# A change to a kernel

A Trainium2 kernel in raw Bass. Each change is traced through the code before it is run; then its result is given, and at the end why.

## The inputs

From the reference program:

~~~python
kernel_name = 'mk_macaron_d1_jaxref_r8_d8ef2b'
_drawn_inputs = setup_inputs
def setup_inputs(seed: int=0):
    np.random.seed(seed)
    _w = jnp.asarray
    def _L0_attn_setup():
        import jax, jax.numpy as jnp
        import numpy as np
        D_MODEL = 128
        N_HEADS = 16
        D_HEAD = D_MODEL // N_HEADS
        BATCH = 2
        SEQ = 256
        key = jax.random.key(seed)
        ks = jax.random.split(key, 5)
        s = 1.0 / np.sqrt(D_MODEL)
        return {'x': jax.random.normal(ks[0], (BATCH, SEQ, D_MODEL), dtype=jnp.float32), 'W_qkv': jax.random.normal(ks[1], (3 * D_MODEL, D_MODEL), dtype=jnp.float32) * s, 'b_qkv': jax.random.normal(ks[2], (3 * D_MODEL,), dtype=jnp.float32) * 0.01, 'W_out': jax.random.normal(ks[3], (D_MODEL, D_MODEL), dtype=jnp.float32) * s, 'b_out': jax.random.normal(ks[4], (D_MODEL,), dtype=jnp.float32) * 0.01}
    _L0_attn_in = _L0_attn_setup()
    def _L0_ffn_setup():
        import jax, jax.numpy as jnp
        import numpy as np
        B, S, D = (2, 256, 128)
        H, E, P, K = (8, 8, 128, 2)
        SCALE = 1.0 / np.sqrt(P)
        def _get_sel_gate(x, w, route_scale):
            logits = jnp.einsum('bsd,ed->bse', x, w).astype(jnp.float32)
            raw = logits.reshape(x.shape[0], x.shape[1], H, E)
            probs = jax.nn.sigmoid(raw)
            vals, idx = jax.lax.top_k(probs, K)
            vals = vals / jnp.clip(vals.sum(-1, keepdims=True), 1e-09)
            vals = vals * route_scale
            gate = (jax.nn.one_hot(idx, E, dtype=vals.dtype) * vals[..., None]).sum(-2)
            return gate
        key = jax.random.key(seed)
        ks = jax.random.split(key, 8)
        std = 1.0 / np.sqrt(D)
        return {'x': jax.random.normal(ks[0], (B, S, D), jnp.float32), 'q_w': jax.random.normal(ks[1], (H * P, D), jnp.float32) * std, 'k_w': jax.random.normal(ks[2], (H * P, D), jnp.float32) * std, 'v_w': jax.random.normal(ks[3], (H * E, D, P), jnp.float32) * std, 'o_w': jax.random.normal(ks[4], (H * E, P, D), jnp.float32) * (1.0 / np.sqrt(H * P)), 'sel_v_w': jax.random.normal(ks[5], (H * E, D), jnp.float32) * std, 'sel_o_w': jax.random.normal(ks[6], (H * E, D), jnp.float32) * std, 'route_scale': jnp.ones((1,), jnp.float32)}
    _L0_ffn_in = _L0_ffn_setup()
    _d = {'L0_attn_x': _L0_attn_in['x'], 'L0_attn_W_qkv': _L0_attn_in['W_qkv'], 'L0_attn_b_qkv': _L0_attn_in['b_qkv'], 'L0_attn_W_out': _L0_attn_in['W_out'], 'L0_attn_b_out': _L0_attn_in['b_out'], 'L0_ffn_q_w': _L0_ffn_in['q_w'], 'L0_ffn_k_w': _L0_ffn_in['k_w'], 'L0_ffn_v_w': _L0_ffn_in['v_w'], 'L0_ffn_o_w': _L0_ffn_in['o_w'], 'L0_ffn_sel_v_w': _L0_ffn_in['sel_v_w'], 'L0_ffn_sel_o_w': _L0_ffn_in['sel_o_w'], 'L0_ffn_route_scale': _L0_ffn_in['route_scale']}
    _x0 = _d['L0_attn_x']
    _d['L0_attn_x'] = jax.random.normal(jax.random.fold_in(jax.random.key(seed), 1), (4, 512, 128), dtype=_x0.dtype)
    del _x0
    return _d
def setup_inputs(seed=0):
    import zlib
    import numpy as np
    out = dict(_drawn_inputs(seed))
    spreads = {}
    factors = {'L0_attn_b_qkv': 5.929, 'L0_attn_b_out': 5.428}
    for name, (base, spread) in spreads.items():
        noise = np.random.default_rng([zlib.crc32(name.encode()), seed]).standard_normal(out[name].shape)
        drawn = base * np.exp(spread * noise) if base else spread * noise
        out[name] = jnp.asarray(drawn.astype(out[name].dtype))
    for name, factor in factors.items():
        out[name] = (out[name] * factor).astype(out[name].dtype)
    return out
~~~

## The kernel

This version passes the check below. Parts that the changes do not touch are left out, as marked.

~~~python
from contextlib import ExitStack
import numpy as np
import concourse.bass as bass
from concourse import mybir
F32 = mybir.dt.float32
F32R = mybir.dt.float32r
ALU = mybir.AluOpType
ACT = mybir.ActivationFunctionType
AX = mybir.AxisListType
B, S, D = 4, 512, 128
P = 128
QT = S // P
H, E = 8, 8
HE = H * E
G = 4
NH, DH = 16, 8
NG, GH = 4, 4
R = 32
LN_EPS = 1e-5
FFN_SCALE = 1.0 / float(np.sqrt(P))
MHA_SCALE = 1.0 / float(np.sqrt(DH))
UNITS = H * QT
MU = NG * QT * GH
class Chain:
    def __init__(self, eng, sem):
        self.eng, self.sem, self.done, self.base = eng, sem, 0, 0
    def then(self, ins):
        ins.then_inc(self.sem, 1)
        self.done += 1
        return ins
    def settle(self):
        self.eng.wait_ge(self.sem, self.base + self.done)
    def link(self, ins):
        self.then(ins)
        self.settle()
    def enter(self, i, per):
        self.before, self.per = self.done + 0, per
        self.base, self.done = i * per + self.before, 0
    def leave(self, trips):
        assert self.done == self.per, (self.done, self.per)
        self.base, self.done = 0, self.before + trips * self.per
def macaron_kernel(nc, x, W_qkv, b_qkv, W_out, b_out, q_w, k_w, v_w, o_w, sel_v_w, sel_o_w, route_scale, out):
    ctx = ExitStack()
    with ctx:
        def sb(name, shape, dt=F32, at=ctx):
            return at.enter_context(nc.sbuf_tensor(name, shape, dt))
        def sem(name):
            return ctx.enter_context(nc.semaphore(name))
        xs = sb("xs", [P, B * QT, D])
        wv = sb("wv", [P, 2, HE, P], F32R)
        wo = sb("wo", [P, 2, HE, D], F32R)
# ... lines 52 to 66 left out
        xn = sb("xn", [P, QT, D])
        cnt = sb("cnt", [P, QT * 2 * H, E])
        cmp_ = sb("cmp", [P, QT * 2 * H, E])
        gsum = sb("gsum", [P, QT * 2 * H])
# ... lines 71 to 77 left out
        xhl = sb("xhl", [D, 2, S], F32R)
# ... lines 79 to 86 left out
            chl = sb("chl", [P, 2, S], F32R, base)
# ... lines 88 to 117 left out
        bank = [ctx.enter_context(nc.psum_tensor(f"bank{i}", [P, 512], F32)) for i in range(8)]
        gb = bank[0:4]
# ... lines 120 to 153 left out
        pt_act = sem("pt_act")
        pt_dve = sem("pt_dve")
        av_mm = sem("av_mm")
# ... lines 157 to 159 left out
        v0_mm = sem("v0_mm")
        v1_mm = sem("v1_mm")
        o0_mm = sem("o0_mm")
        o1_mm = sem("o1_mm")
        v_act = sem("v_act")
        v_dve = sem("v_dve")
        o_act = sem("o_act")
        o_dve = sem("o_dve")
        v_fold = sem("v_fold")
        o_acc = sem("o_acc")
        x_ffn = sem("x_ffn")
# ... lines 171 to 195 left out
        SMALL = 9 * 16
        block = ctx.enter_context(nc.Block())
        @block.sync
        def _(sp):
# ... lines 200 to 215 left out
            with sp.Fori(0, B) as b:
                sp.wait_ge(x_ffn, b + (B + 2))
                sp.dma_start(out_v[:, bass.ts(b, QT), :], xs[:, bass.ts(b, QT), :]).then_inc(stored, 16)
            sp.wait_ge(stored, 16 * B)
        @block.tensor
        def _(pe):
            mm, tr = nc.tensor.matmul, nc.tensor.transpose
            def split3(o, hi, lo, rhi, rlo):
                mm(o, hi, rhi, start=True, stop=False)
                mm(o, hi, rlo, start=False, stop=False)
                return mm(o, lo, rhi, start=False, stop=True)
            def prep_transpose(n, free):
                pe.wait_ge(xn_ready, n + 1)
                free()
                for k in range(QT):
                    last = tr(qc[:, k * P:(k + 1) * P], xn[:, k, :], ident[:])
                last.then_inc(xt_mm, 1)
            def prep_logits(n):
                pe.wait_ge(xt_ready, n + 1)
                for k in range(QT):
                    last = mm(qc[:, k * P:(k + 1) * P], xT[:, k * P:(k + 1) * P], selT[:], start=True, stop=True)
                last.then_inc(lg_mm, 1)
# ... lines 238 to 257 left out
            def ffn_stage(f, b):
                n = 4 * f + b
                t = 8 * f + b
                q, s_, u = 8 * n, UNITS * n, UNITS * n
                def query(h):
                    pe.wait_ge(c_lo, q + h - 1) if h >= 2 else None
                    split3(qc[:], mh[:, 0, h, :], mh[:, 1, h, :], xhl[:, 0, :], xhl[:, 1, :]).then_inc(q_mm, 1)
                def score(h, k):
                    i = QT * h + k
                    if k == 0:
                        pe.wait_ge(q_lo, q + h + 1)
                    if i >= 2:
                        pe.wait_ge(s_exp, s_ + i - 1)
                    c = slice(k * P, (k + 1) * P)
                    split3(sbk[i % 2][:], qhl[:, 0, c], qhl[:, 1, c], xhl[:, 0, :], xhl[:, 1, :]).then_inc(s_mm, 1)
                def values(h, k):
                    i = QT * h + k
                    c = slice(k * P, (k + 1) * P)
                    for half, (done, free) in enumerate(((v0_mm, v_act), (v1_mm, v_dve))):
                        if i >= 1:
                            pe.wait_ge(free, u + i)
                        e = slice(h * E + half * G, h * E + (half + 1) * G)
                        split3(gb[half][:], xhl[:, 0, c], xhl[:, 1, c], wv[:, 0, e, :], wv[:, 1, e, :]).then_inc(done, 1)
                def transposes(h, k):
                    i = QT * h + k
                    pe.wait_ge(s_exp, s_ + i + 1)
                    if i >= 1:
                        pe.wait_ge((pt_act, pt_dve)[(i - 1) % 2], 16 * n + (i - 1) // 2 + 1)
                    for c in range(QT):
                        last = tr(tb[:, c * P:(c + 1) * P], pp[:, i % 2, c * P:(c + 1) * P], ident[:])
                    last.then_inc(t_mm, 1)
                def context(h):
                    pe.wait_ge(pt_act, 16 * n + 2 * h + 2)
                    pe.wait_ge(pt_dve, 16 * n + 2 * h + 2)
                    pe.wait_ge(v_fold, u + QT * (h + 1))
                    if h < H - 1:
                        pe.wait_ge(q_lo, q + h + 2)
                    for c in range(QT):
                        last = mm(qc[:], vv[:, h % 2, c, :], pt[:, c, :], start=(c == 0), stop=(c == QT - 1))
                    last.then_inc(av_mm, 1)
                def outputs(h, k):
                    i = QT * h + k
                    c = slice(k * P, (k + 1) * P)
                    if k == 0:
                        pe.wait_ge(c_lo, q + h + 1)
                    if i == 0:
                        pe.wait_ge(x_ffn, n + 1)
                    for half, (done, free) in enumerate(((o0_mm, o_act), (o1_mm, o_dve))):
                        if i >= 1:
                            pe.wait_ge(free, u + i)
                        e = slice(h * E + half * G, h * E + (half + 1) * G)
                        split3(gb[2 + half][:], chl[:, 0, c], chl[:, 1, c], wo[:, 0, e, :], wo[:, 1, e, :]).then_inc(done, 1)
                pe.wait_ge(prep_done, t + 1)
                if f == 1:
                    pe.wait_ge(x_mha, B + 1)
                query(0)
                for k in range(QT):
                    values(0, k)
                for h in range(H):
                    for k in range(QT):
                        score(h, k)
                        if h < H - 1:
                            if k == QT - 1:
                                query(h + 1)
                            values(h + 1, k)
                        if k >= 1:
                            transposes(h, k - 1)
                        if h >= 1:
                            outputs(h - 1, k)
                        if (h, k) == (3, 0):
                            prep_transpose(t + 1, lambda: pe.wait_ge(c_lo, q + 3))
                        if (h, k) == (3, 2):
                            prep_logits(t + 1)
                            pe.wait_ge(lg_exp, t + 2)
                    transposes(h, QT - 1)
                    context(h)
                for k in range(QT):
                    outputs(H - 1, k)
            def mha_stage(b):
                t = B + b
                m = MU * b
                def stack(g):
                    for c, w in enumerate((wqs, wks)):
                        n = 2 * g + c
                        if n >= 1:
                            pe.wait_ge(qkf_ready, 2 * NG * b + n)
                        mm(qc[:], w[:, g, :], xT[:], start=True, stop=True).then_inc(qk_mm, 1)
                def score(i):
                    g, k, j = i // (QT * GH), i // GH % QT, i % GH
                    if i % (QT * GH) == 0:
                        pe.wait_ge(qk_ready, 2 * NG * b + 2 * g + 2)
                    if i >= GH:
                        pe.wait_ge(m_exp, m + i - GH + 1)
                    r = slice(R * j, R * j + R)
                    mm(bank[j][:], qk[r, g % 2, 0, k * P:(k + 1) * P], qk[r, g % 2, 1, :],
                       start=True, stop=True).then_inc(ms_mm, 1)
                def transposes(i):
                    pe.wait_ge(m_exp, m + i + 1)
                    if i >= 2:
                        pe.wait_ge((mpt_act, mpt_dve)[i % 2], MU // 2 * b + i // 2)
                    for c in range(QT):
                        last = tr(sbk[i % 2][:, c * P:(c + 1) * P], pm[:, i % GH, c * P:(c + 1) * P], ident[:])
                    last.then_inc(mt_mm, 1)
                def context(g, k):
                    a = QT * g + k
                    pe.wait_ge(mpt_act, MU // 2 * b + GH // 2 * (a + 1))
                    pe.wait_ge(mpt_dve, MU // 2 * b + GH // 2 * (a + 1))
                    if k == 0 and g == 0:
                        pe.wait_ge(vext_ready, b + 1)
                    if k == 0 and g >= 1:
                        pe.wait_ge(ot_ready, NG * b + g)
                    for c in range(QT):
                        for j in range(GH):
                            last = mm(tb[R * j:R * j + R, k * P:(k + 1) * P], vext[:, c, GH * g + j, :],
                                      ptm[:, j, c, :], start=(c == 0), stop=(c == QT - 1), skip_group_check=True)
                    last.then_inc(mav_mm, 1)
                def out_transposes(g):
                    pe.wait_ge(ot_ready, NG * b + g + 1)
                    if g < NG - 1:
                        pe.wait_ge(qkf_ready, 2 * NG * b + 2 * min(g + 2, NG))
                    for k in range(QT):
                        last = tr(qc[:, k * P:(k + 1) * P], oT[:, k * P:(k + 1) * P], ident[:])
                    last.then_inc(ott_mm, 1)
                pe.wait_ge(xt_ready, t + 1)
                pe.wait_ge(lg_exp, t + 1)
                pe.wait_ge(prep_done, t + 1)
                pe.wait_ge(x_ffn, B + 1)
                pe.wait_ge(x_mha, b + 1)
                for k in range(QT):
# ... lines 387 to 390 left out
                LEAD = 3
# ... lines 392 to 431 left out
        def _(act):
            activation = nc.scalar.activation
            def prep(n):
                act.wait_ge(xt_mm, n + 1)
                activation(xT[:], qc[:], ACT.Copy).then_inc(xt_ready, 1)
            def prep_exp(n):
                act.wait_ge(lg_mm, n + 1)
                activation(xn[:].rearrange("p t d -> p (t d)"), qc[:], ACT.Exp, scale=-1.0).then_inc(lg_exp, 1)
            act.wait_ge(mh_mm, 1)
            for h in range(2):
# ... lines 442 to 451 left out
            def ffn_stage(f, b):
                n = 4 * f + b
                t = 8 * f + b
                q, u = 8 * n, UNITS * n
                def query(h):
                    act.wait_ge(q_mm, q + h + 1)
                    activation(qhl[:, 0, :], qc[:], ACT.Copy).then_inc(q_hi, 1)
                def context(h):
                    act.wait_ge(av_mm, q + h + 1)
                    activation(chl[:, 0, :], qc[:], ACT.Copy).then_inc(c_hi, 1)
                def values(h, k):
                    i = QT * h + k
                    act.wait_ge(v0_mm, u + i + 1)
                    if i >= 2:
                        act.wait_ge(v_fold, u + i - 1)
                    for e in range(G):
                        last = activation(vt[:, i % 2, e * P:(e + 1) * P], gb[0][:, e * P:(e + 1) * P], ACT.Copy,
                                          scale=gate[:, k, h * E + e:h * E + e + 1])
                    last.then_inc(v_act, 1)
                def softmax(h, k):
                    i = QT * h + k
                    act.wait_ge(s_min, u + i + 1)
                    if i >= 2:
                        act.wait_ge(t_mm, u + i - 1)
                    activation(pp[:, i % 2, :], sbk[i % 2][:], ACT.Exp, bias=nmin[:, h % 2, k:k + 1], scale=-1.0,
                               accum_out=den[:, h % 2, k:k + 1]).then_inc(s_exp, 1)
                def copy_pt(h, k):
                    i = QT * h + k
                    act.wait_ge(t_mm, u + i + 1)
                    if k == 0 and h >= 1:
                        act.wait_ge(av_mm, q + h)
                    activation(pt[:, :, k * P:(k + 1) * P], tb[:].rearrange("p (c q) -> p c q", c=QT),
                               ACT.Copy).then_inc(pt_act, 1)
                def outputs(h, k):
                    i = QT * h + k
                    act.wait_ge(o0_mm, u + i + 1)
                    if k == 0:
                        act.wait_ge(gn_ready, q + h + 1)
                    if h >= 1 and i - QT >= 2:
                        act.wait_ge(o_acc, (UNITS - QT) * n + i - QT - 1)
                    o = acc[:, k, :] if h == 0 else ot[:, i % 2, :]
                    for e in range(G):
                        last = activation(o[:, e * D:(e + 1) * D], gb[2][:, e * D:(e + 1) * D], ACT.Copy,
                                          scale=gn[:, h % 2, k, e:e + 1])
                    last.then_inc(o_act, 1)
                act.wait_ge(prep_done, t + 1)
                act.wait_ge(x_ffn, n + 1)
                if f == 1:
                    act.wait_ge(x_mha, B + 1)
                query(0)
                for k in range(QT):
                    values(0, k)
                for h in range(H):
                    for k in range(QT):
                        softmax(h, k)
                        if h < H - 1:
                            if k == QT - 1:
                                query(h + 1)
                            values(h + 1, k)
                        if k % 2 == 1:
                            copy_pt(h, k - 1)
                        if h >= 1:
                            outputs(h - 1, k)
                        if (h, k) == (3, 0):
                            prep(t + 1)
                        if (h, k) == (3, 2):
                            prep_exp(t + 1)
                    context(h)
                for k in range(QT):
                    outputs(H - 1, k)
            def mha_stage(b):
                t = B + b
                m = MU * b
                def stack(g):
                    for c in range(2):
                        n = 2 * g + c
                        act.wait_ge(qk_mm, 2 * NG * b + n + 1)
                        if n >= 2:
                            act.wait_ge(qk_ready, 2 * NG * b + n - 1)
                        activation(qkf[:, c, :], qc[:], ACT.Identity,
                                   bias=bst[:, c * NG + g:c * NG + g + 1]).then_inc(qkf_ready, 1)
                def softmax(i):
                    act.wait_ge(m_max, m + i + 1)
                    if i >= GH:
                        act.wait_ge(mt_mm, m + i - GH + 1)
                    activation(pm[:, i % GH, :], bank[i % GH][:], ACT.Exp,
                               bias=mmax[:, i % GH:i % GH + 1], scale=-1.0).then_inc(m_exp, 1)
                def copy_pt(i):
                    act.wait_ge(mt_mm, m + i + 1)
                    if i >= GH:
                        act.wait_ge(mav_mm, QT * NG * b + i // GH)
                    activation(ptm[:, i % GH, :, :].rearrange("p c q -> p (c q)"), sbk[i % 2][:],
                               ACT.Copy).then_inc(mpt_act, 1)
                def copy_out(g):
                    act.wait_ge(mav_mm, QT * NG * b + QT * (g + 1))
                    if g >= 1:
                        act.wait_ge(ott_mm, NG * b + g)
                    activation(oT[:], tb[:], ACT.Copy).then_inc(ot_ready, 1)
                act.wait_ge(x_ffn, B + 1)
                act.wait_ge(x_mha, b + 1)
                stack(0)
                for i in range(MU):
                    g, u = i // (QT * GH), i % (QT * GH)
                    softmax(i)
                    if i % 2 == 1:
                        copy_pt(i - 1)
                    if g >= 1 and u == 1:
                        copy_out(g - 1)
                    if g < NG - 1 and u == 7:
                        stack(g + 1)
                    if g == NG - 1 and u == 7:
                        prep(t + 1)
                    if g == NG - 1 and u == 10:
                        prep_exp(t + 1)
                copy_out(NG - 1)
                act.wait_ge(ont_mm, b + 1)
                activation(oT[:], sbk[0][:], ACT.Copy).then_inc(ont_ready, 1)
# ... lines 569 to 572 left out
            with act.Fori(0, B) as b:
                ffn_stage(1, b)
        @block.vector
        def _(dve):
            v = nc.vector
            own = Chain(dve, dve_own)
            PREP = 12 + 3 * (E - 1)
            FFN_OWN = PREP + H
            MHA_OWN = PREP + 3 * NG
            def normalise(n, nb):
                for k in range(QT):
                    last = v.bn_stats(st[:, k, :], xs[:, nb * QT + k, :])
                own.link(last)
                v.memset(tick[:], 0.0)
                for k in range(QT):
                    last = v.bn_aggr(mv[:, k, :], st[:, k, :])
                last.then_inc(mv_ready, 1)
                dve.wait_ge(rstd_ready, n + 1)
                for k in range(QT):
                    last = v.tensor_scalar(xn[:, k, :], xs[:, nb * QT + k, :], mv[:, k, 0:1], rstd[:, k:k + 1],
                                           ALU.subtract, ALU.mult)
                last.then_inc(xn_ready, 1)
            def gates(n):
                pr = xn[:].rearrange("p t (g e) -> p (t g) e", e=E)
                dve.wait_ge(lg_exp, n + 1)
                own.link(v.memset(cnt[:], 0.0))
                own.link(v.tensor_scalar_add(pr, pr, 1.0))
                own.link(v.reciprocal(pr, pr))
                for k in range(1, E):
                    own.link(v.tensor_tensor(cmp_[:, :, 0:E - k], pr[:, :, 0:E - k], pr[:, :, k:E], ALU.is_ge))
                    own.link(v.tensor_tensor(cnt[:, :, k:E], cnt[:, :, k:E], cmp_[:, :, 0:E - k], ALU.add))
                    own.link(v.tensor_tensor(cnt[:, :, 0:E - k], cnt[:, :, 0:E - k], cmp_[:, :, 0:E - k], ALU.subtract))
                M = QT * 2 * H
                own.link(v.tensor_tensor(cmp_[:], cnt[:], thr[:].unsqueeze(1).to_broadcast([P, M, E]), ALU.is_lt))
                own.link(v.tensor_tensor(pr, pr, cmp_[:], ALU.mult))
                own.link(v.tensor_reduce(gsum[:], pr, AX.X, ALU.add))
                own.link(v.tensor_scalar_max(gsum[:], gsum[:], 1e-9))
                own.link(v.reciprocal(gsum[:], gsum[:]))
                own.link(v.tensor_tensor(gsum[:].rearrange("p (t g) -> p t g", t=QT),
                                         gsum[:].rearrange("p (t g) -> p t g", t=QT),
                                         rsb[:].unsqueeze(1).to_broadcast([P, QT, 2 * H]), ALU.mult))
                own.link(v.tensor_tensor(pr, pr,
                                         gsum[:].unsqueeze(2).to_broadcast([P, M, E]), ALU.mult))
            def commit(free):
                free()
                v.tensor_copy(gate[:].rearrange("p t d -> p (t d)"), xn[:].rearrange("p t d -> p (t d)"))
                own.link(v.tensor_copy(xhl[:, 0, :], xT[:]))
                v.tensor_tensor(xhl[:, 1, :], xT[:], xhl[:, 0, :].bitcast(F32), ALU.subtract).then_inc(prep_done, 1)
            v.memset(ones[:], 1.0)
            v.memset(ph[:], -0.5)
            v.memset(eps[:], LN_EPS)
            v.memset(wqs[:], 0.0)
            v.memset(wks[:], 0.0)
            for e in range(E):
                v.memset(thr[:, e:e + 1], float(e - (E - 3)))
            own.link(v.memset(brow[:], 0.0))
            v.tensor_copy(ones[:], ones[:]).then_inc(ones_set, 1)
            v.memset(gsum[:], 0.0).then_inc(x_mha, 1)
            dve.wait_ge(x_first, 16)
            normalise(0, 0)
            dve.wait_ge(small_in, SMALL)
            heads = braw[:].rearrange("p (h c) -> p h c", h=NH)
            for r in range(3):
                c = slice(DH * r, DH * r + DH)
                v.tensor_scalar_mul(brow[0:1, 0:NG, :].rearrange("p g (j r) -> p (g j) r", j=GH)[:, :, c],
                                    heads[:, :, 0:DH], -MHA_SCALE)
                v.tensor_copy(brow[0:1, NG:2 * NG, :].rearrange("p g (j r) -> p (g j) r", j=GH)[:, :, c],
                              heads[:, :, DH:2 * DH])
            v.memset(brow[0:1, 2 * NG, :].rearrange("p (j r) -> p j r", j=GH)[:, :, 2 * DH:3 * DH], -1.0)
# ... lines 642 to 647 left out
            for r in range(3):
                c = slice(DH * r, DH * r + DH)
                v.tensor_scalar_mul(wqs[:].rearrange("p g (j r) -> p (g j) r", j=GH)[:, :, c], wh[:, :, 0:DH], -MHA_SCALE)
                v.tensor_copy(wks[:].rearrange("p g (j r) -> p (g j) r", j=GH)[:, :, c], wh[:, :, DH:2 * DH])
# ... lines 652 to 654 left out
            v.tensor_copy(bvb[:], bank[5][:, 0:NH * DH])
            v.tensor_copy(rsb[:, 0:H], bank[5][:, P:P + 1].to_broadcast([P, H]))
            own.link(v.tensor_scalar_mul(rsb[:, H:2 * H], bank[5][:, P:P + 1].to_broadcast([P, H]), 0.5))
            dve.wait_ge(mh_scaled, 1)
            own.link(v.tensor_copy(mh[:, 0, :, :], mf[:]))
            v.tensor_tensor(mh[:, 1, :, :], mf[:], mh[:, 0, :, :].bitcast(F32), ALU.subtract)
            gates(0)
            for n in range(2 * H):
                w = (wv, wo)[n % 2]
# ... lines 664 to 669 left out
            def ffn_stage(f, b):
# ... lines 671 to 673 left out
                nb = (b + 1) % B
                def query(h):
                    dve.wait_ge(q_hi, q + h + 1)
                    v.tensor_tensor(qhl[:, 1, :], qc[:], qhl[:, 0, :].bitcast(F32), ALU.subtract).then_inc(q_lo, 1)
                def context(h):
                    dve.wait_ge(c_hi, q + h + 1)
                    v.tensor_tensor(chl[:, 1, :], qc[:], chl[:, 0, :].bitcast(F32), ALU.subtract).then_inc(c_lo, 1)
                def row_max(h, k):
                    i = QT * h + k
                    dve.wait_ge(s_mm, u + i + 1)
                    v.tensor_reduce(nmin[:, h % 2, k:k + 1], sbk[i % 2][:], AX.X, ALU.min).then_inc(s_min, 1)
                def values(h, k):
                    i = QT * h + k
                    dve.wait_ge(v1_mm, u + i + 1)
                    dve.wait_ge(v_act, u + i + 1)
                    for e in range(G):
                        o = vt[:, i % 2, e * P:(e + 1) * P]
                        last = v.scalar_tensor_tensor(o, gb[1][:, e * P:(e + 1) * P],
                                                      gate[:, k, h * E + G + e:h * E + G + e + 1], o, ALU.mult, ALU.add)
                    last.then_inc(v_dve, 1)
                def outputs(h, k):
                    i = QT * h + k
                    dve.wait_ge(o1_mm, u + i + 1)
                    dve.wait_ge(o_act, u + i + 1)
                    if k == 0:
                        dve.wait_ge(gn_ready, q + h + 1)
                    row = acc[:, k, :] if h == 0 else ot[:, i % 2, :]
                    for e in range(G):
                        o = row[:, e * D:(e + 1) * D]
                        last = v.scalar_tensor_tensor(o, gb[3][:, e * D:(e + 1) * D],
                                                      gn[:, h % 2, k, G + e:G + e + 1], o, ALU.mult, ALU.add)
                    last.then_inc(o_dve, 1)
                def copy_pt(h, k):
                    i = QT * h + k
                    dve.wait_ge(t_mm, u + i + 1)
                    v.tensor_copy(pt[:, :, k * P:(k + 1) * P], tb[:].rearrange("p (c q) -> p c q", c=QT))\
                        .then_inc(pt_dve, 1)
                def output_gates(h):
                    dve.wait_ge(s_exp, u + QT * (h + 1))
                    own.link(v.reciprocal(rden[:, h % 2, :], den[:, h % 2, :]))
                    v.tensor_tensor(gn[:, h % 2, :, :], gate[:, :, HE + h * E:HE + (h + 1) * E],
                                             rden[:, h % 2, :].unsqueeze(2).to_broadcast([P, QT, E]), ALU.mult)\
                        .then_inc(gn_ready, 1)
                if f == 1:
                    dve.wait_ge(x_mha, B + 1)
                query(0)
                for k in range(QT):
                    values(0, k)
                for h in range(H):
                    for k in range(QT):
                        row_max(h, k)
                        if h < H - 1:
                            if k == QT - 1:
                                query(h + 1)
                            values(h + 1, k)
                        if k == 2:
                            copy_pt(h, 1)
                        if h >= 1:
                            outputs(h - 1, k)
                        if (h, k) == (1, 0):
                            dve.wait_ge(x_ffn, n + 1)
                            normalise(t + 1, nb)
                        if (h, k) == (3, 3):
                            gates(t + 1)
                    copy_pt(h, QT - 1)
                    output_gates(h)
                    context(h)
                commit(lambda: dve.wait_ge(gn_ready, q + H))
                for k in range(QT):
                    outputs(H - 1, k)
            def mha_stage(b):
                t = B + b
                m = MU * b
                nb = (b + 1) % B
                def stack(g):
                    for c in range(2):
                        dve.wait_ge(qkf_ready, 2 * NG * b + 2 * g + c + 1)
                        if g >= 2:
                            dve.wait_ge(ms_mm, m + QT * GH * (g - 1))
                        o = qk[:, g % 2, c, :]
                        own.link(v.tensor_copy(o, qkf[:, c, :]))
                        v.scalar_tensor_tensor(o, o.bitcast(F32), bst[:, 2 * NG + c:2 * NG + c + 1], qkf[:, c, :],
                                               ALU.mult, ALU.add).then_inc(qk_ready, 1)
                def row_max(i):
                    dve.wait_ge(ms_mm, m + i + 1)
                    v.tensor_reduce(mmax[:, i % GH:i % GH + 1], bank[i % GH][:], AX.X, ALU.min).then_inc(m_max, 1)
                def copy_pt(i):
                    dve.wait_ge(mt_mm, m + i + 1)
                    if i >= GH:
                        dve.wait_ge(mav_mm, QT * NG * b + i // GH)
                    v.tensor_copy(ptm[:, i % GH, :, :].rearrange("p c q -> p (c q)"), sbk[i % 2][:])\
                        .then_inc(mpt_dve, 1)
                def over_sums(g):
                    dve.wait_ge(ott_mm, NG * b + g + 1)
                    o = qc[:].rearrange("p (k j r) -> p k j r", k=QT, j=GH)
                    own.link(v.reciprocal(mrd[:], o[:, :, :, DH]))
                    v.tensor_tensor(oN[:, :, GH * g:GH * g + GH, :], o[:, :, :, 0:DH],
                                    mrd[:].unsqueeze(3).to_broadcast([P, QT, GH, DH]), ALU.mult).then_inc(on_ready, 1)
                dve.wait_ge(x_ffn, B + 1)
                v.memset(vext[:, :, :, DH:DH + 1], 1.0)
                v.memset(vext[:, :, :, DH + 1:R], 0.0)
                dve.wait_ge(mv_mm, b + 1)
                v.tensor_tensor(vext[:, :, :, 0:DH], qc[:].rearrange("p (k h c) -> p k h c", k=QT, h=NH),
                                bvb[:].rearrange("p (h c) -> p h c", h=NH).unsqueeze(1).to_broadcast([P, QT, NH, DH]),
                                ALU.add).then_inc(vext_ready, 1)
                stack(0)
                for i in range(MU):
                    g, u = i // (QT * GH), i % (QT * GH)
                    row_max(i)
                    if i % 2 == 0 and i >= 2:
                        copy_pt(i - 1)
                    if g >= 1 and u == 4:
                        over_sums(g - 1)
                    if g < NG - 1 and u == 8:
                        stack(g + 1)
                    if g == 2 and u == 12:
                        normalise(t + 1, nb)
                    if g == NG - 1 and u == 11:
                        gates(t + 1)
                copy_pt(MU - 1)
                over_sums(NG - 1)
                commit(lambda: None)
                dve.wait_ge(proj_mm, b + 1)
                xb = xs[:, bass.ts(b, QT), :]
                v.tensor_tensor(xb, xb, sbk[1][:].rearrange("p (k d) -> p k d", k=QT), ALU.add).then_inc(x_mha, 1)
# ... lines 799 to 811 left out
        def _(pool):
            g_ = nc.gpsimd
            own = Chain(pool, pool_own)
            PREP = 1
            def rstd_(n):
                pool.wait_ge(mv_ready, n + 1)
                own.link(g_.tensor_tensor(ve[:], mv[:, :, 1], eps[:], ALU.add))
                g_.tensor_tensor(rstd[:], ve[:], ph[:], ALU.pow).then_inc(rstd_ready, 1)
            own.link(g_.memset(ident[:], 0.0))
            g_.affine_select(out=ident[:], in_=ident[:], compare_op=ALU.not_equal, fill=1.0, base=0,
                             pattern=[[-1, P]], channel_multiplier=1).then_inc(ident_set, 1)
            g_.memset(ptick[:], 0.0).then_inc(x_ffn, 1)
            pool.wait_ge(ones_set, 1)
            rstd_(0)
            def ffn_stage(f, b):
                n = 4 * f + b
                t = 8 * f + b
                u = UNITS * n
                def fold_values(h, k):
                    i = QT * h + k
                    pool.wait_ge(v_dve, u + i + 1)
                    a = vt[:, i % 2, :]
                    own.link(g_.tensor_tensor(a[:, 0:2 * P], a[:, 0:2 * P], a[:, 2 * P:4 * P], ALU.add))
                    if k == 0 and h >= 2:
                        pool.wait_ge(av_mm, 8 * n + h - 1)
                    g_.tensor_tensor(vv[:, h % 2, k, :], a[:, 0:P], a[:, P:2 * P], ALU.add).then_inc(v_fold, 1)
                def add_outputs(h, k):
                    i = QT * h + k
                    pool.wait_ge(o_dve, u + i + 1)
                    g_.tensor_tensor(acc[:, k, :], acc[:, k, :], ot[:, i % 2, :], ALU.add).then_inc(o_acc, 1)
                for k in range(QT):
                    fold_values(0, k)
                for h in range(H):
                    for k in range(QT):
                        if h < H - 1:
                            fold_values(h + 1, k)
                        if h >= 2:
                            add_outputs(h - 1, k)
                        if (h, k) == (1, 0):
                            rstd_(t + 1)
                for k in range(QT):
                    add_outputs(H - 1, k)
                pool.wait_ge(o_acc, (UNITS - QT) * (n + 1))
                own.link(g_.tensor_tensor(acc[:, :, 0:2 * D], acc[:, :, 0:2 * D], acc[:, :, 2 * D:4 * D], ALU.add))
                own.link(g_.tensor_tensor(acc[:, :, 0:D], acc[:, :, 0:D], acc[:, :, D:2 * D], ALU.add))
                xb = xs[:, bass.ts(b, QT), :]
                g_.tensor_tensor(xb, xb, acc[:, :, 0:D], ALU.add).then_inc(x_ffn, 1)
            FFN_OWN = UNITS + PREP + 2
            with pool.Fori(0, B) as b:
# ... lines 861 to 863 left out
            with pool.Fori(0, B) as b:
                own.enter(b, PREP)
                rstd_(B + b + 1)
            own.leave(B)
            with pool.Fori(0, B) as b:
# ... lines 869 to 871 left out
_INS = ["L0_attn_x", "L0_attn_W_qkv", "L0_attn_b_qkv", "L0_attn_W_out", "L0_attn_b_out", "L0_ffn_q_w", "L0_ffn_k_w",
        "L0_ffn_v_w", "L0_ffn_o_w", "L0_ffn_sel_v_w", "L0_ffn_sel_o_w", "L0_ffn_route_scale"]
def kernel(**inputs):
# ... lines 875 to 878 left out
    for name in _INS:
        a = np.ascontiguousarray(inputs[name])
        arrays[f"in_{name}"] = a
        args.append(nc.dram_tensor(f"in_{name}", a.shape, mybir.dt.from_np(a.dtype), kind="ExternalInput").ap())
    out = nc.dram_tensor("out_x", (B, S, D), F32, kind="ExternalOutput").ap()
# ... lines 884 to 887 left out
~~~

## The check

Each version is built for the chip and then run in the instruction-level simulator with its race detector on. The run must end, and the outputs must be finite and agree with the reference within bounds. A version can fail by a data race, a semaphore race, a deadlock, NaN or inf, wrong values, a read of memory that it has not written, or a refusal by the build. The simulator fills memory that was never written with NaN and refuses most reads of bytes that still belong to an earlier tile.

## Change 1, to the kernel above

~~~diff
--- before.py
+++ after.py
@@ -270,19 +270,19 @@
                         pe.wait_ge(s_exp, s_ + i - 1)
                     c = slice(k * P, (k + 1) * P)
                     split3(sbk[i % 2][:], qhl[:, 0, c], qhl[:, 1, c], xhl[:, 0, :], xhl[:, 1, :]).then_inc(s_mm, 1)
-                def values(h, k):
+                def values(h, k, half):
                     i = QT * h + k
                     c = slice(k * P, (k + 1) * P)
-                    for half, (done, free) in enumerate(((v0_mm, v_act), (v1_mm, v_dve))):
-                        if i >= 1:
-                            pe.wait_ge(free, u + i)
-                        e = slice(h * E + half * G, h * E + (half + 1) * G)
-                        split3(gb[half][:], xhl[:, 0, c], xhl[:, 1, c], wv[:, 0, e, :], wv[:, 1, e, :]).then_inc(done, 1)
+                    done, free = ((v0_mm, v_act), (v1_mm, v_dve))[half]
+                    if i >= 1:
+                        pe.wait_ge(free, u + i)
+                    e = slice(h * E + half * G, h * E + (half + 1) * G)
+                    split3(gb[half][:], xhl[:, 0, c], xhl[:, 1, c], wv[:, 0, e, :], wv[:, 1, e, :]).then_inc(done, 1)
                 def transposes(h, k):
                     i = QT * h + k
                     pe.wait_ge(s_exp, s_ + i + 1)
                     if i >= 1:
-                        pe.wait_ge((pt_act, pt_dve)[(i - 1) % 2], 16 * n + (i - 1) // 2 + 1)
+                        pe.wait_ge((pt_dve, pt_act)[(i - 1) % 2], 16 * n + (i - 1) // 2 + 1)
                     for c in range(QT):
                         last = tr(tb[:, c * P:(c + 1) * P], pp[:, i % 2, c * P:(c + 1) * P], ident[:])
                     last.then_inc(t_mm, 1)
@@ -295,44 +295,54 @@
                     for c in range(QT):
                         last = mm(qc[:], vv[:, h % 2, c, :], pt[:, c, :], start=(c == 0), stop=(c == QT - 1))
                     last.then_inc(av_mm, 1)
-                def outputs(h, k):
+                def outputs(h, k, half):
                     i = QT * h + k
                     c = slice(k * P, (k + 1) * P)
-                    if k == 0:
+                    done, free = ((o0_mm, o_act), (o1_mm, o_dve))[half]
+                    if k == 0 and half == 0:
                         pe.wait_ge(c_lo, q + h + 1)
-                    if i == 0:
+                    if i == 0 and half == 0:
                         pe.wait_ge(x_ffn, n + 1)
-                    for half, (done, free) in enumerate(((o0_mm, o_act), (o1_mm, o_dve))):
-                        if i >= 1:
-                            pe.wait_ge(free, u + i)
-                        e = slice(h * E + half * G, h * E + (half + 1) * G)
-                        split3(gb[2 + half][:], chl[:, 0, c], chl[:, 1, c], wo[:, 0, e, :], wo[:, 1, e, :]).then_inc(done, 1)
+                    if i >= 1:
+                        pe.wait_ge(free, u + i)
+                    e = slice(h * E + half * G, h * E + (half + 1) * G)
+                    split3(gb[2 + half][:], chl[:, 0, c], chl[:, 1, c], wo[:, 0, e, :], wo[:, 1, e, :]).then_inc(done, 1)
                 pe.wait_ge(prep_done, t + 1)
                 if f == 1:
                     pe.wait_ge(x_mha, B + 1)
                 query(0)
                 for k in range(QT):
-                    values(0, k)
+                    values(0, k, 0)
+                    values(0, k, 1)
                 for h in range(H):
+                    more, past = h < H - 1, h >= 1
                     for k in range(QT):
+                        if more:
+                            values(h + 1, k, 0)
+                        if past and k > 0:
+                            outputs(h - 1, k, 0)
                         score(h, k)
-                        if h < H - 1:
-                            if k == QT - 1:
-                                query(h + 1)
-                            values(h + 1, k)
+                        if more:
+                            values(h + 1, k, 1)
+                        if past and k == 0:
+                            outputs(h - 1, k, 0)
+                        if past:
+                            outputs(h - 1, k, 1)
                         if k >= 1:
                             transposes(h, k - 1)
-                        if h >= 1:
-                            outputs(h - 1, k)
                         if (h, k) == (3, 0):
                             prep_transpose(t + 1, lambda: pe.wait_ge(c_lo, q + 3))
                         if (h, k) == (3, 2):
                             prep_logits(t + 1)
+                    transposes(h, QT - 1)
+                    if more:
+                        if h == 3:
                             pe.wait_ge(lg_exp, t + 2)
-                    transposes(h, QT - 1)
+                        query(h + 1)
                     context(h)
                 for k in range(QT):
-                    outputs(H - 1, k)
+                    outputs(H - 1, k, 0)
+                    outputs(H - 1, k, 1)
             def mha_stage(b):
                 t = B + b
                 m = MU * b
@@ -478,7 +488,7 @@
                 def copy_pt(h, k):
                     i = QT * h + k
                     act.wait_ge(t_mm, u + i + 1)
-                    if k == 0 and h >= 1:
+                    if k == 1 and h >= 1:
                         act.wait_ge(av_mm, q + h)
                     activation(pt[:, :, k * P:(k + 1) * P], tb[:].rearrange("p (c q) -> p c q", c=QT),
                                ACT.Copy).then_inc(pt_act, 1)
@@ -502,20 +512,24 @@
                 for k in range(QT):
                     values(0, k)
                 for h in range(H):
+                    more, past = h < H - 1, h >= 1
                     for k in range(QT):
+                        if more:
+                            values(h + 1, k)
+                        if past and k > 0:
+                            outputs(h - 1, k)
                         softmax(h, k)
-                        if h < H - 1:
-                            if k == QT - 1:
-                                query(h + 1)
-                            values(h + 1, k)
-                        if k % 2 == 1:
-                            copy_pt(h, k - 1)
-                        if h >= 1:
+                        if past and k == 0:
                             outputs(h - 1, k)
+                        if k == 2:
+                            copy_pt(h, 1)
                         if (h, k) == (3, 0):
                             prep(t + 1)
                         if (h, k) == (3, 2):
                             prep_exp(t + 1)
+                    copy_pt(h, QT - 1)
+                    if more:
+                        query(h + 1)
                     context(h)
                 for k in range(QT):
                     outputs(H - 1, k)
@@ -579,7 +593,9 @@
             PREP = 12 + 3 * (E - 1)
             FFN_OWN = PREP + H
             MHA_OWN = PREP + 3 * NG
-            def normalise(n, nb):
+            M = QT * 2 * H
+            pr = xn[:].rearrange("p t (g e) -> p (t g) e", e=E)
+            def statistics(nb):
                 for k in range(QT):
                     last = v.bn_stats(st[:, k, :], xs[:, nb * QT + k, :])
                 own.link(last)
@@ -587,22 +603,23 @@
                 for k in range(QT):
                     last = v.bn_aggr(mv[:, k, :], st[:, k, :])
                 last.then_inc(mv_ready, 1)
+            def normalise(n, nb):
                 dve.wait_ge(rstd_ready, n + 1)
                 for k in range(QT):
                     last = v.tensor_scalar(xn[:, k, :], xs[:, nb * QT + k, :], mv[:, k, 0:1], rstd[:, k:k + 1],
                                            ALU.subtract, ALU.mult)
                 last.then_inc(xn_ready, 1)
-            def gates(n):
-                pr = xn[:].rearrange("p t (g e) -> p (t g) e", e=E)
+            def sigmoids(n):
                 dve.wait_ge(lg_exp, n + 1)
                 own.link(v.memset(cnt[:], 0.0))
                 own.link(v.tensor_scalar_add(pr, pr, 1.0))
                 own.link(v.reciprocal(pr, pr))
-                for k in range(1, E):
+            def ranks(*distances):
+                for k in distances:
                     own.link(v.tensor_tensor(cmp_[:, :, 0:E - k], pr[:, :, 0:E - k], pr[:, :, k:E], ALU.is_ge))
                     own.link(v.tensor_tensor(cnt[:, :, k:E], cnt[:, :, k:E], cmp_[:, :, 0:E - k], ALU.add))
                     own.link(v.tensor_tensor(cnt[:, :, 0:E - k], cnt[:, :, 0:E - k], cmp_[:, :, 0:E - k], ALU.subtract))
-                M = QT * 2 * H
+            def weights():
                 own.link(v.tensor_tensor(cmp_[:], cnt[:], thr[:].unsqueeze(1).to_broadcast([P, M, E]), ALU.is_lt))
                 own.link(v.tensor_tensor(pr, pr, cmp_[:], ALU.mult))
                 own.link(v.tensor_reduce(gsum[:], pr, AX.X, ALU.add))
@@ -611,8 +628,11 @@
                 own.link(v.tensor_tensor(gsum[:].rearrange("p (t g) -> p t g", t=QT),
                                          gsum[:].rearrange("p (t g) -> p t g", t=QT),
                                          rsb[:].unsqueeze(1).to_broadcast([P, QT, 2 * H]), ALU.mult))
-                own.link(v.tensor_tensor(pr, pr,
-                                         gsum[:].unsqueeze(2).to_broadcast([P, M, E]), ALU.mult))
+                own.link(v.tensor_tensor(pr, pr, gsum[:].unsqueeze(2).to_broadcast([P, M, E]), ALU.mult))
+            def gates(n):
+                sigmoids(n)
+                ranks(*range(1, E))
+                weights()
             def commit(free):
                 free()
                 v.tensor_copy(gate[:].rearrange("p t d -> p (t d)"), xn[:].rearrange("p t d -> p (t d)"))
@@ -629,6 +649,7 @@
             v.tensor_copy(ones[:], ones[:]).then_inc(ones_set, 1)
             v.memset(gsum[:], 0.0).then_inc(x_mha, 1)
             dve.wait_ge(x_first, 16)
+            statistics(0)
             normalise(0, 0)
             dve.wait_ge(small_in, SMALL)
             heads = braw[:].rearrange("p (h c) -> p h c", h=NH)
@@ -706,6 +727,8 @@
                 def copy_pt(h, k):
                     i = QT * h + k
                     dve.wait_ge(t_mm, u + i + 1)
+                    if k == 0 and h >= 1:
+                        dve.wait_ge(av_mm, q + h)
                     v.tensor_copy(pt[:, :, k * P:(k + 1) * P], tb[:].rearrange("p (c q) -> p c q", c=QT))\
                         .then_inc(pt_dve, 1)
                 def output_gates(h):
@@ -720,23 +743,29 @@
                 for k in range(QT):
                     values(0, k)
                 for h in range(H):
+                    more, past = h < H - 1, h >= 1
                     for k in range(QT):
                         row_max(h, k)
-                        if h < H - 1:
-                            if k == QT - 1:
-                                query(h + 1)
+                        if more:
                             values(h + 1, k)
-                        if k == 2:
-                            copy_pt(h, 1)
-                        if h >= 1:
+                        if past:
                             outputs(h - 1, k)
-                        if (h, k) == (1, 0):
-                            dve.wait_ge(x_ffn, n + 1)
-                            normalise(t + 1, nb)
-                        if (h, k) == (3, 3):
-                            gates(t + 1)
-                    copy_pt(h, QT - 1)
+                        if k % 2 == 1:
+                            copy_pt(h, k - 1)
+                    if h == 1:
+                        dve.wait_ge(x_ffn, n + 1)
+                        statistics(nb)
+                    if h == 2:
+                        normalise(t + 1, nb)
+                    if more:
+                        query(h + 1)
                     output_gates(h)
+                    if h == 3:
+                        sigmoids(t + 1)
+                    if h in (4, 5, 6):
+                        ranks(*((1, 2), (3, 4), (5, 6, 7))[h - 4])
+                    if h == 7:
+                        weights()
                     context(h)
                 commit(lambda: dve.wait_ge(gn_ready, q + H))
                 for k in range(QT):
@@ -786,6 +815,8 @@
                         over_sums(g - 1)
                     if g < NG - 1 and u == 8:
                         stack(g + 1)
+                    if g == 2 and u == 6:
+                        statistics(nb)
                     if g == 2 and u == 12:
                         normalise(t + 1, nb)
                     if g == NG - 1 and u == 11:
@@ -847,8 +878,8 @@
                             fold_values(h + 1, k)
                         if h >= 2:
                             add_outputs(h - 1, k)
-                        if (h, k) == (1, 0):
-                            rstd_(t + 1)
+                    if h == 1:
+                        rstd_(t + 1)
                 for k in range(QT):
                     add_outputs(H - 1, k)
                 pool.wait_ge(o_acc, (UNITS - QT) * (n + 1))
~~~

### Trace

1. Hunks in diff order.
 - PE `values` and `outputs` take `half`. Banks gb[0..3]; v0_mm/v1_mm, o0_mm/o1_mm, v_act/v_dve, o_act/o_dve.
 - PE `transposes` swaps the pair to `(pt_dve, pt_act)` (tb).
 - PE loop: half 0 of values and, for k > 0, of outputs moves before `score`, and `query(h + 1)` moves after `transposes(h, QT - 1)` together with the lg_exp wait (qc).
 - ACT: the av_mm wait moves to `k == 1`. It now copies k=1 and k=3, values and, for k > 0, outputs precede softmax, and query is late.
 - DVE: `normalise` splits into `statistics` + `normalise`, and `gates` into `sigmoids`, `ranks`, `weights` (xn, cnt, cmp_, gsum, mv, st). The prologue adds `statistics(0)`.
 - DVE `copy_pt` gains an av_mm wait at k=0 and now serves k=0 and k=2. Gates are spread over h=3..7.
 - MHA: `statistics(nb)` at g=2, u=6.
 - Pool: `rstd_` after the h=1 loop.

2. pt ownership. DVE copies at `k % 2 == 1`: items (h,0) and (h,2). ACT copies (h,1) at k=2 and (h,3) after the loop. PE at i waits for copy i-1: i=1 waits pt_dve ≥ 16n+1, i=2 waits pt_act ≥ 16n+1, i=3 waits pt_dve ≥ 16n+2, and i=31 waits pt_dve ≥ 16n+16. All match the new owners. `context(h)` wants 2h+2 of each, and each engine makes two copies per h. Closed.

3. Is pt overwritten under context(h-1)? DVE's first copy of h waits `av_mm, q + h`. ACT's first is k=1 and waits the same value. The k=2 and k=3 copies follow those waits on in-order engines. At h=0 neither waits, but both engines passed an av_mm-derived wait in the previous stage: ACT by `av_mm, q + h + 1`, DVE by c_hi. Closed.

4. qc under the late query. For h=0, query(1) has no c_lo wait, but score(0,0) already waited q_lo ≥ q+1, so both reads of query(0) are over. For h=1, query(2) waits c_lo ≥ q+1, which is context(0) read. For h=6, query(7) waits c_lo ≥ q+6, contexts 0..5. Then context(h) overwrites qc after `q_lo, q + h + 2`, and DVE increments q_lo only after q_hi. At h=3, `prep_transpose` waits c_lo ≥ q+3, the logits matmuls wait xt_ready, and query(4) waits lg_exp ≥ t+2. No reader of qc is overrun.

5. qhl. ACT's `query(h+1)` write waits q_mm. PE issues that query after scores (h,0..3), and the Trainium skill states that matmuls complete in program order. DVE's low half waits q_hi. Likewise chl: ACT `context(h)` waits av_mm ≥ q+h+1, and outputs(h-1,3) precede context(h) on PE. Closed.

6. Does half 0 before `score` close a cycle? Middle trip (h=4, k=1). PE values(5,1,0) waits v_act for (5,0), which ACT does first in its trip k=0. PE outputs(3,1,0) waits o_act for (3,0). ACT does that after softmax(4,0), which needs score(4,0) from the previous PE trip. ACT values(5,1) needs the fold of item (4,3), already issued. ACT outputs(3,1) needs o0_mm, posted before score(4,1), and o_acc for item (2,3), a Pool trip of h=3. Then score, row_max and softmax follow. PE values(5,1,1) and outputs(3,1,1) wait DVE items of k=0. No cycle.

7. At k=2, ACT outputs(3,2) needs o_acc for (3,0). Pool does it at (4,0) after fold_values(5,0), which needs v_dve of (5,0) and av_mm ≥ 8n+4, context(3): both done. At k=3, ACT needs add of (3,1), whose o_dve comes from DVE trip k=1. DVE copy_pt(4,0) at k=1 needs PE transposes(4,0), at the end of PE trip k=1. ACT copy_pt(4,1) at k=2 needs transposes(4,1), which waits pt_dve for (4,0). DVE copy_pt(4,2) at k=3 needs transposes(4,2), which waits pt_act for (4,1). After the loop transposes(4,3) waits pt_dve for (4,2), ACT copies, then query(5). The chain advances.

8. pp and sbk. softmax(h,2) waits t_mm for (h,0), posted on PE trip k=1. score(h,3) waits s_exp for (h,1). First trip h=0: `past` is false, and ACT values(1,0), i=4, waits v_fold ≥ u+3, available from the lead-in. Last trip h=7: `more` is false; tail outputs(7,k) wait gn_ready ≥ q+8, posted before context(7) on DVE.

9. Statistics and rstd. DVE posts mv_ready after the h=1 loop. Pool reaches `rstd_` after fold(2,3), which needs DVE values(2,3), at trip (1,3). DVE's h=1 loop needs no Pool work past that. Normalise follows at the end of h=2, and PE waits xn_ready at (3,0), past context(2). DVE finishes normalise, query(3), output_gates(2), context(2) without PE's h=3. Is mv read before it lands? `rstd_ready` follows Pool's wait on mv_ready, so bn_aggr completed.

10. Does xs[nb] change between the two halves? Pool updates only xs[b] at stage end, and nb differs from b. For f=0, b=3, nb=0, `x_ffn, n + 1` covers the earlier updates. In MHA, DVE itself updates xs[b] after the loop. The statistics at u=6 and normalise at u=12 leave mv and st untouched in between; rstd is written there by Pool, and normalise waits `rstd_ready`.

11. Spread gates. xn is written by prep_exp at (3,2), after ACT waited xt_mm. sigmoids waits lg_exp ≥ t+2 after h=3, ranks run (1,2), (3,4), (5,6,7) at h=4,5,6, weights at h=7, commit after. No printed access to xn, cnt, cmp_ or gsum intervenes. Each op is linked, as a same-engine read-after-write requires by the Trainium skill. All seven distances are covered.

12. Chain count: statistics 1, sigmoids 3, ranks 21, weights 7, commit 1 = 33 = `12 + 3 * (E - 1)`; output_gates adds 8. In MHA the same 33, so `leave` holds. Pool's rstd_ still links once.

13. commit overwrites gate and xhl. Row_max(7,3) waited the last s_mm, and DVE values waited v1_mm and v_act for (7,3), so PE and ACT readers are finished. gn[h%2] rewritten at output_gates(h): readers of h-2 ended at trip (h-1,3), ACT's covered by o_act, DVE's own by the linked reciprocal in output_gates(h). No hazard.

14. The omitted start of DVE ffn_stage holds its index bases, so those values cannot be checked. Operands and engines of moved instructions keep their memories; DVE and ACT both may read tb in PSUM. No fault was found. The riskiest new access is DVE's copy into pt for k=0, closed by `dve.wait_ge(av_mm, q + h)`; next is query(h+1) ahead of context(h) in qc, closed by the c_lo and q_lo waits. The forecast is that the version passes.

Verdict before the run: it passes the check (chance of passing: 92 in 100).

### Result

The version passed the check.

## Why change 1 passed

A near version deadlocked:

~~~text
DeadlockException: Deadlock detected!
simulate(): machine quiescent with 18 timeline(s) still parked — deadlock:
  core 0 I-3627: parked on SemWait { wait: SyncWait { sync_type: semaphore, id: 145, ant_name: Some("v_fold"), wait_mode: sem_ge_reg, wait_value: None, wait_reg: Some("Activation_tmp_3588") }, receive_overhead_ns: 8 }
  core 0 I-418: parked on SemWait { wait: SyncWait { sync_type: semaphore, id: 129, ant_name: Some("s_exp"), wait_mode: sem_ge_reg, wait_value: None, wait_reg: Some("PE_tmp_307") }, receive_overhead_ns: 12 }
[cut]
~~~

From that version to this one:

~~~diff
--- before.py
+++ after.py
@@ -596,5 +596,5 @@
             M = QT * 2 * H
             pr = xn[:].rearrange("p t (g e) -> p (t g) e", e=E)
-            def normalise(n, nb):
+            def statistics(nb):
                 for k in range(QT):
                     last = v.bn_stats(st[:, k, :], xs[:, nb * QT + k, :])
@@ -604,4 +604,5 @@
                     last = v.bn_aggr(mv[:, k, :], st[:, k, :])
                 last.then_inc(mv_ready, 1)
+            def normalise(n, nb):
                 dve.wait_ge(rstd_ready, n + 1)
                 for k in range(QT):
@@ -649,4 +650,5 @@
             v.memset(gsum[:], 0.0).then_inc(x_mha, 1)
             dve.wait_ge(x_first, 16)
+            statistics(0)
             normalise(0, 0)
             dve.wait_ge(small_in, SMALL)
@@ -753,4 +755,6 @@
                     if h == 1:
                         dve.wait_ge(x_ffn, n + 1)
+                        statistics(nb)
+                    if h == 2:
                         normalise(t + 1, nb)
                     if more:
@@ -812,4 +816,6 @@
                     if g < NG - 1 and u == 8:
                         stack(g + 1)
+                    if g == 2 and u == 6:
+                        statistics(nb)
                     if g == 2 and u == 12:
                         normalise(t + 1, nb)
@@ -873,6 +879,6 @@
                         if h >= 2:
                             add_outputs(h - 1, k)
-                        if (h, k) == (1, 0):
-                            rstd_(t + 1)
+                    if h == 1:
+                        rstd_(t + 1)
                 for k in range(QT):
                     add_outputs(H - 1, k)
~~~

The riskiest place is Pool's blocking wait for `mv_ready` inside its fold sequence.

In the near version Pool calls `rstd_(t + 1)` at `(h, k) == (1, 0)`, right after `fold_values(2, 0)`. At that point 9 folds of the stage are done. DVE posts `mv_ready` only under `if h == 1:` after its k loop, so it must first finish `values(2, 3)`, which waits for ACT. ACT's `values(2, 3)` has i = 11 and waits `v_fold` ≥ u + 10, the fold of (2, 1), which stands behind Pool's wait. The cycle is Pool, DVE, ACT, Pool.

The message shows ACT parked on `v_fold`. PE is parked on `s_exp`, likely in `transposes(1, 3)`, because ACT runs `softmax(1, 3)` after the blocked `values(2, 3)`. The message does not print Pool's or DVE's wait; those follow from the code.

This version places `rstd_(t + 1)` under `if h == 1:` after Pool's k loop. All folds through (2, 3), 12 in number, precede it. Of DVE they need only work that precedes `statistics(nb)`, and the `av_mm` wait in `fold_values(2, 0)` needs only context(0), which PE issues before its h = 1 loop, so `mv_ready` arrives. The split lets DVE wait for `rstd_ready` only after the h = 2 loop. The deciding rule, in-order waits that must not form a cycle, comes from the code and the message.

On a chip. No chip run of this version is shown, and a pass in the simulator leaves that open.

The trace in hindsight. The forecast was right. Step 9 decided it: Pool reaches `rstd_` only after fold (2,3), and DVE's h = 1 loop needs no Pool work past that. The wait that makes this matter, ACT's `v_fold` ≥ u + i - 1, was counted in step 6 for (5,1) but not for (2,3), where it gives u + 10; the claim in step 9 still holds. The pass settles the doubts about the interleaved halves in steps 6 to 8 and the link count of 33 in step 12 for the simulator. Step 14 named the index bases at the start of DVE's `ffn_stage` as left out; the run raised nothing there.

To carry over. When a producer's post moves to the end of a loop, check each consumer engine that blocks on it: every item that the loop still needs from that engine, through buffer-reuse waits on a third engine too, must be issued before the blocking wait.
